# A change to a kernel

A Trainium2 kernel in raw Bass. Each change is traced through the code before it is run; then its result is given, and at the end why.

## The inputs

The reference program's inputs, by name, type and shape:

~~~text
x: float32 [1250, 512]
src: int32 [41250]
dst: int32 [41250]
edge_attr_8: float32 [41250, 8]
L0_gnn_ln_g: float32 [512]
L0_gnn_ln_b: float32 [512]
L0_gnn_Wq: float32 [512, 512]
L0_gnn_bq: float32 [512]
L0_gnn_Wk: float32 [512, 512]
L0_gnn_bk: float32 [512]
L0_gnn_Wv: float32 [512, 512]
L0_gnn_bv: float32 [512]
L0_gnn_W1: float32 [512, 512]
L0_gnn_b1: float32 [512]
L0_gnn_W2: float32 [512, 512]
L0_gnn_b2: float32 [512]
L0_mix_Wq: float32 [512, 512]
L0_mix_bq: float32 [512]
L0_mix_Wk: float32 [512, 512]
L0_mix_bk: float32 [512]
L0_mix_Wv: float32 [512, 512]
L0_mix_bv: float32 [512]
L0_mix_Wp: float32 [512, 512]
L0_mix_bp: float32 [512]
~~~

## The kernel

This version passes the check below. Parts that the changes do not touch are left out, as marked.

~~~python
import concourse.bass as bass
from concourse import mybir
from contextlib import ExitStack
F32 = mybir.dt.float32
BF16 = mybir.dt.bfloat16
I32 = mybir.dt.int32
U32 = mybir.dt.uint32
ALU = mybir.AluOpType
ACT = mybir.ActivationFunctionType
AX = mybir.AxisListType
N, D, H = 1250, 512, 8
HD = D // H
E = 41250
P = 128
NT = 10
NP = NT * P
LAST = N - (NT - 1) * P
KC = D // P
PIECES = ((0, 4), (4, 4), (8, 2))
HV = HD + 1
SCALE = HD ** -0.5
EPS = 1e-5
RNE = 12582912.0
QL = 125
CJ = 15
NCH = 22
CE = QL * CJ
HALO = 65
WIN = HALO + CJ
RING = 11
THIRDS = ((0, 6), (6, 15), (15, NCH))
X = 110
COLS = N + X
CELLS = NP * COLS
FAR = 4.0e6
EMPTY = 1.2345678
BIG = 2.0 ** 126
FLOOR = -9.0e37
SLOTS = 16
AHEAD = tuple(57 * k + 85 for k in range(NCH))
EDGE = tuple(min(a, N) for a in AHEAD[:-1]) + (COLS,)
PARTS = tuple(-(-(b - a) // 57) for a, b in zip((0,) + EDGE, EDGE))
GROUPS = ((0, 512), (512, 512), (1024, COLS - 1024))
READY = (10, 19, 22)
NW = 3 * NT
NU = NW * 4
GT = E // QL
SW = D + 2 * H
# ... lines 49 to 55 stand in the diff
def cols_of(j):
    return min(sum(PIECES[j]) * P, N) - PIECES[j][0] * P
def blocks(g):
    d0, n = GROUPS[g]
    return ((0, P, 8), (P, LAST, 9), (N - d0, X, None)) if g == 2 else tuple((i * P, P, d0 // P + i) for i in range(4))
def on_act(u):
    return u % 4 in ODD_ON_ACT[u // 4 // NT]
def laid(u, hh):
    return u > 5 and (u % 4, hh) in OVER_MASK[u // 4 // NT] and not partly_written(USE_OF["s", u, hh] - NB)
def partly_written(r):
    return USES[r][0] == "t" and rows_of(USES[r][1] // 4 % NT) < P
def lay_order(d):
    late = d // 2 >= 2 * NT
    if d % 2:
        order = ((1, 0), (0, 0), (0, 1), (1, 1))
    else:
        order = ((0, 0), (0, 1), (1, 1)) if late else ((1, 1), (0, 0), (0, 1))
# ... lines 73 to 78 stand in the diff
    def __init__(self, eng, sem):
        self.eng, self.sem, self.n = eng, sem, 0
    def inc(self, instruction):
        instruction.then_inc(self.sem, 1)
        self.n += 1
    def link(self, instruction):
        self.inc(instruction)
        self.eng.wait_ge(self.sem, self.n)
K_BEHIND = {("q", 1, 1): 0, ("k", 1, 0): 1, ("k", 1, 2): 2, ("v", 4): 3, ("v", 6): 4, ("v", 7): 5,
            ("q", 2, 3): 6, ("k", 2, 3): 7, ("v", 9): 8, ("mq", 0, 1): 9}
TAU = [("x", 0, k) for k in range(KC)] + [("x", 1, k) for k in range(KC)] + [("k", 0)]
TAU += [("x", 2, k) for k in range(KC)] + [("k", t) for t in range(1, NT)]
TAU_OF = {what: i for i, what in enumerate(TAU)}
PROJ = [("w1t", m) for m in range(KC)] + [("w12", m) for m in range(KC)] + [("parts",), ("ball",)]
for _j, (_t0, _n) in enumerate(PIECES):
    PROJ += [("q", _j, m) for m in range(KC)] + [("k", _j, m) for m in range(KC)] + [("v", _t0 + i) for i in range(_n)]
for _j, (_t0, _n) in enumerate(PIECES):
    if _j < 2:
        PROJ += [("mq", _j, m) for m in range(KC)]
    for i in range(_n):
        PROJ += [("mk", _t0 + i), ("mv", _t0 + i)]
        if _t0 + i == 0:
            PROJ += [("brow",)]
PROJ += [("mq", 2, 0), ("mq", 2, 1), ("den", 0), ("kvt",), ("mq", 2, 2), ("mq", 2, 3)] + [("kvw", k) for k in range(KC)]
PROJ += [("den", 1), ("den", 2)] + [("my", t) for t in range(NT - 1)]
PROJ_OF = {what: i for i, what in enumerate(PROJ)}
USES = []
for _d in range(ND + 4):
    _w, _q = _d // 2, _d % 2
    if _d < ND:
        USES += [("s",) + x for x in four(_d)]
    if _q == 0 and 2 * NT <= _w - 2 < NW - 1:
        USES += [("r", _w - 2)]
    if _q == 1 and NT <= _w - 1 < NW:
        USES += [("f", _w - 1)]
    if _d == ND + 1:
        USES += [("r", NW - 1)]
    if _q == 1 and 2 * NT <= _w - 2 < NW:
        USES += [("y", _w - 2)]
    if _q == 1 and 2 * NT <= _w + 1 < NW:
        USES += [("l", _w + 1)]
    if 1 <= _d <= ND:
        USES += [("t",) + x for x in four(_d - 1)]
USE_OF = {what: i for i, what in enumerate(USES)}
LAID = [x for d in range(ND) for x in lay_order(d)]
LAID_OF = {x: i for i, x in enumerate(LAID)}
def gps_layer(nc, x, src, dst, w_edge, ln_g, ln_b, Wq, bq, Wk, bk, Wv, bv, W1, b1, W2, b2,
              mWq, mbq, mWk, mbk, mWv, mbv, mWp, mbp, out):
    ctx = ExitStack()
    with ctx:
        ctx.enter_context(nc.allow_non_contiguous_dma(reason="columns of biases; rows of edges"))
        def sb(name, shape, dt=F32):
            return ctx.enter_context(nc.sbuf_tensor(name, shape, dt))
        def sem(name):
            return ctx.enter_context(nc.semaphore(name))
        def dram(name, shape):
            return nc.dram_tensor(name, shape, F32).ap()
        w_tab = dram("w_tab", [CELLS, H])
        kv_rows = dram("kv_rows", [N, 2 * D])
        q_rows = dram("q_rows", [NP, D])
        state = dram("state", [NP, SW])
        XRES = sb("XRES", [P, NT, D])
        KT = sb("KT", [P, KC, COLS])
        QT = sb("QT", [P, KC, NP])
        V = sb("V", [P, NT, D])
        QMN = sb("QMN", [P, KC * NP])
        pay = sb("pay", [P, RING, CJ, H])
        idx = sb("idx", [P, NCH, CJ], U32)
        oc = sb("oc", [QL, NCH, CJ])
        dc = sb("dc", [QL, NCH, CJ])
        AR = sb("AR", [P, 21568 - KC * X])
        ident = sb("ident", [P, P])
        identb = sb("identb", [P, P], BF16)
        ztile = sb("ztile", [P, 57 * H])
        tri = sb("tri", [QL, QL])
        ones = sb("ones", [QL, P])
        iota = sb("iota", [P, P])
        lane = sb("lane", [P, 1])
        limits = sb("limits", [P, NCH])
        bias_row = [sb(f"bias_row{i}", [P, D]) for i in range(3)]
# ... lines 159 to 225 left out
        same = QMN[0:QL, 3040:3520].bitcast(BF16).rearrange("p (j h) -> p j h", j=CJ)
# ... lines 227 to 238 left out
        sW, dW = ([to[0:QL, m, 4 * P:4 * P + (b - a) * WIN].bitcast(I32).rearrange("p (k w) -> p k w", w=WIN)
                   for m, (a, b) in enumerate(THIRDS)] for to in (QT, KT))
# ... lines 241 to 246 left out
        PT = [[[half[2 * i + hh] for hh in range(2)] for i in range(4)] for half in (wide, wide, narrow)]
# ... lines 248 to 250 left out
        ws = [sets, sets, [tight[0], tight[1], sets[2], tight[2]]]
        KVx = [ar(10240 + 1024 * i, 1024) for i in range(3)]
        pen = [ar(14192 + 256 * i, 256).bitcast(BF16) for i in range(2)]
# ... lines 254 to 276 left out
        g_new = ar(20032, SW, QL)
        g_o, g_d, g_wi = (ar(20560 + i, 1, QL).bitcast(U32) for i in range(3))
        g_rec = ar(20563, H)
        g_init = ar(20571, SW)
        bank = [ctx.enter_context(nc.psum_tensor(f"bank{i}", [P, 512], F32)) for i in range(8)]
        s_const = sem("consts_ready")
        s_zt = sem("empty_tile_ready")
        s_pad = sem("pads_ready")
        s_edges = [sem(f"edges_loaded{i}") for i in range(3)]
        s_win = sem("first_windows_loaded")
        s_x = [sem(f"x_loaded{j}") for j in range(3)]
        s_xb = sem("x_loaded_first_half")
        s_xpad = sem("x_padded")
        s_col = sem("columns_loaded")
        s_colp = sem("columns_turned")
        s_cols = sem("columns_ready")
        s_row = sem("rows_loaded")
        s_w4 = [sem(f"weights_loaded{i}") for i in range(4)]
        s_mk_l, s_mv_l, s_mp_l, s_w1_l, s_w2_l = (sem(n) for n in (
            "mk_loaded", "mv_loaded", "mp_loaded", "w1_loaded", "w2_loaded"))
        s_empty = [sem(f"emptied{i}") for i in range(4)]
        s_pay = [sem(f"weights_of_edges{i}") for i in range(4)]
        s_idx = sem("cells_ready")
        s_sc = [sem(f"scattered{i}") for i in range(2)]
        s_lists = sem("losers_listed")
        s_wx = sem("loser_weights")
        s_xs = sem("losers_scattered")
        s_tot = sem("loser_totals")
        s_base = sem("loser_bases")
        s_hot = sem("loser_slots_ready")
        s_xdp = sem("loser_destinations")
        s_xd = sem("loser_index_ready")
        s_viol = sem("violations_ready")
        s_flagp = sem("violations_summed")
        s_flag = sem("flag_ready")
        s_chk = sem("weights_to_check_loaded")
        s_ck = sem("windows_read")
        s_kvx = [sem(f"loser_rows_loaded{i}") for i in range(3)]
        s_d, s_a, s_p = sem("dve_chain"), sem("act_chain"), sem("pool_chain")
        s_mvr = sem("moments_ready")
        s_sq1 = sem("root1_ready")
        s_v2 = sem("var2_ready")
        s_sq2 = sem("root2_ready")
        s_r2 = sem("gain2_ready")
        s_r2p = sem("gain2_spread")
        s_r2b = sem("gain2_row_ready")
        s_xn = sem("normed")
        s_res = sem("residual_ready")
        s_tt = sem("transposed")
        s_ta = sem("transposes_taken")
        s_td = sem("inputs2_ready")
        s_pr = sem("projected")
        s_pf = [sem(f"projection_taken{i}") for i in range(4)]
        s_bp = sem("biases_folded")
        s_fq = sem("query_parts_copied")
        s_fk = sem("key_parts_copied")
        s_fr = sem("value_parts_copied")
        s_be = sem("biases_ready")
        s_krow = sem("k_rows_staged")
        s_kvst = [sem(f"kv_rows_stored{i}") for i in range(2)]
        s_vst = sem("v_rows_stored")
        s_mqn = sem("mix_q_min")
        s_mqe = sem("mix_q_parts")
        s_qm = sem("mix_q_ready")
        s_mkn = sem("mix_k_min")
        s_mke = sem("mix_k_exp")
        s_km = sem("mix_k_ready")
        s_kv = sem("mix_kv_summed")
        s_kve = sem("mix_kv_ready")
        s_z = sem("mix_z_ready")
        s_zs = sem("mix_z_spread")
        s_zm = sem("mix_q_scaled")
        s_kw = sem("mix_weights_moved")
        s_ly = sem("last_mix_ready")
        s_la = sem("last_mix_added")
        s_wl = [sem(f"tile_loaded{i}") for i in range(2)]
        s_laid = sem("mask_laid")
        s_pen = sem("mask_ready")
        s_s = [sem(f"scores_ready{i}") for i in range(4)]
        s_bk = [sem(f"bank_read{i}") for i in range(NB)]
        s_nm = sem("shift_ready")
        s_exp = sem("exp_ready")
        s_t = sem("probs_transposed")
        s_pv = sem("values_summed")
        s_vfa = sem("first_values_kept")
        s_vfd = sem("values_merged")
        s_df = sem("shift_change_ready")
        s_fo = sem("shift_factor_ready")
        s_r = sem("inverse_ready")
        s_fp = sem("factor_spread")
        s_rb = sem("inverse_copied")
        s_rp = sem("inverse_spread")
        s_y = sem("y_ready")
        s_var = sem("var_ready")
        s_sqr = sem("root_ready")
        s_fin = sem("final_ready")
        s_out = sem("out_stored")
        s_lg = sem("final_gain_ready")
        s_o = sem("final_normed")
        s_ol = sem("last_rows_normalised")
        s_g0 = sem("general_rows_ready")
        s_gl = sem("general_edges_loaded")
        s_gq = sem("general_q_stored")
        s_g1 = sem("general_edges_taken")
        s_gg = sem("general_rows_gathered")
        s_gp = sem("general_products_ready")
        s_g2 = sem("general_weighted")
        s_g3 = sem("general_shifted")
        s_ga = sem("general_exp_ready")
        s_g4 = sem("general_weights_ready")
        s_g5 = sem("general_state_ready")
        s_gw = sem("general_state_stored")
        s_gf = sem("general_state_loaded")
        s_g6 = sem("general_values_ready")
        s_g7 = sem("general_added")
        s_gd = sem("general_dve_chain")
        s_kxp = sem("loser_k_transposed")
        block = ctx.enter_context(nc.Block())
        wv = lambda a: a.rearrange("(k p) n -> p k n", p=P)
        colv = lambda a: a.rearrange("(k p) -> p k", p=P)
        def view(ap, offset, dims):
            return bass.AP(tensor=ap.tensor, offset=offset, ap=[list(d) for d in dims])
        def scattered(eng, k):
            for i in range(2):
                n = (k + 1 - i) // 2
                if n > 0:
                    eng.wait_ge(s_sc[i], 16 * CJ * n)
        def taken(eng, what):
            r = PROJ_OF[what]
            eng.wait_ge(s_pf[r % 4], r // 4 + 1)
        def use(what):
            return bank[USE_OF[what] % NB][:, :]
        def turned(a, u):
            w = u // 4
            nb, r = len(blocks(w // NT)), rows_of(w % NT)
            return a[:, 0:nb * P] if r == P else a[:, 0:nb * P].rearrange("p (b q) -> p b q", b=nb)[:, :, 0:r]
        def read(what):
            return s_bk[USE_OF[what] % NB]
        def free(eng, what):
            r = USE_OF[what]
            if r >= NB:
                eng.wait_ge(s_bk[r % NB], r // NB)
        def gone(eng, what):
            r = USE_OF[what]
            eng.wait_ge(s_bk[r % NB], r // NB + 1)
        @block.sync
        def _(sp):
            tabz = w_tab.rearrange("(p r c) h -> p r (c h)", p=P, r=NT)
            wq = w_edge.rearrange("(k q j) h -> k q j h", k=NCH, q=QL)
            def load_windows(i):
                a, b = THIRDS[i]
                for e, to in ((src, sW), (dst, dW)):
                    sp.dma_start(to[i][:, :, :], view(e, CE * a - HALO, ((CJ, QL), (CE, b - a), (1, WIN)))).then_inc(s_edges[i], 16)
            def load_first_chunk():
                sp.wait_ge(s_pad, 2)
                for e, to in ((src, sW), (dst, dW)):
                    sp.dma_start(to[0][5:QL, 0, :], view(e, 5 * CJ - HALO, ((CJ, QL - 5), (1, WIN)))).then_inc(s_edges[0], 16)
                    for q in range(5):
                        sp.dma_start(to[0][q:q + 1, 0, HALO - CJ * q:WIN], view(e, 0, ((1, 1), (1, CJ * (q + 1))))).then_inc(s_edges[0], 16)
            def empty(k):
                if k == 0:
                    sp.wait_ge(s_zt, 1)
                if k >= 4:
                    sp.wait_ge(s_empty[k % 4], emptied(k - 4))
                a = EDGE[k - 1] if k else 0
                n = (EDGE[k] - a) * H
# ... lines 443 to 471 left out
            def load_tile(w):
                g, c = w // NT, w % NT
                d0, n = GROUPS[g]
# ... lines 475 to 487 left out
            def store_last():
                for c in range(FIN[1][0], NT):
                    r = rows_of(c)
# ... lines 491 to 507 left out
        def _(pool):
            pool.memset(ztile[:, :], EMPTY).then_inc(s_zt, 1)
            pool.memset(ident[:, :], 0.0).then_inc(s_const, 1)
# ... lines 511 to 515 left out
            pool.affine_select(out=ident[:, :], in_=ident[:, :], compare_op=ALU.not_equal, fill=1.0,
# ... lines 517 to 551 left out
            def general():
# ... lines 553 to 562 left out
                pc = Count(pool, s_p)
                def wait_apart(semaphore, value):
                    pool.wait_ge(semaphore, value)
                    pool.wait_ge(pc.sem, pc.n)
                    pc.inc(pool.tensor_tensor(out=idle[0:1, 0:1], in0=ones[0:1, 0:1], in1=ones[0:1, 0:1], op=ALU.add))
                pc.inc(pool.memset(idle[0:1, 0:1], 0.0))
# ... lines 569 to 613 left out
        def _(act):
            ch = Count(act, s_a)
# ... lines 616 to 626 left out
            for i, a in enumerate((ln_g, ln_b, bq, bk, mbq, b1, b2, mbp)):
# ... lines 628 to 666 left out
            def k_rows(t):
                tau = TAU_OF["k", t]
                r = rows_of(t)
# ... lines 670 to 708 left out
            for i, a in enumerate((bv, mbk, mbv)):
# ... lines 710 to 755 left out
            for j, (t0, n) in enumerate(PIECES):
# ... lines 757 to 784 left out
            def exps(u):
                w, p = u // 4, u % 4
                g, c = w // NT, w % NT
                n = GROUPS[g][1]
                act.wait_ge(s_nm, u + 1)
                for hh in range(2):
                    act.activation(ws[g][u % 4][hh][:, 0:n], ws[g][u % 4][hh][:, 0:n], ACT.Exp, bias=nmx[:, u % 4, hh:hh + 1],
                                   accum_out=DG[g][:, c, 2 * p + hh:2 * p + hh + 1]).then_inc(s_exp, 1)
            def lay_mask(u, hh):
                w = u // 4
                n = GROUPS[w // NT][1]
                act.wait_ge(s_pen, w + 1)
                free(act, ("s", u, hh))
                act.activation(use(("s", u, hh))[:, 0:n], pen[w % 2][:, 0:n], ACT.Copy).then_inc(s_laid, 1)
            def probs(u, hh):
                g = u // 4 // NT
                act.wait_ge(s_t, 2 * u + hh + 1)
                if u >= 4:
                    act.wait_ge(s_pv, u - 3)
                act.activation(turned(PT[g][u % 4][hh], u), turned(use(("t", u, hh)), u), ACT.Copy).then_inc(read(("t", u, hh)), 1)
# ... lines 805 to 818 left out
            def loser_k(w):
                act.wait_ge(s_kxp, w - 2 * NT + 1)
                act.activation(KT[:, :, N:COLS], use(("l", w))[:, 0:KC * X].rearrange("p (k n) -> p k n", k=KC), ACT.Copy).then_inc(read(("l", w)), 1)
# ... lines 822 to 879 left out
        def _(pe):
            mm = nc.tensor.matmul
            def spread(j):
# ... lines 883 to 886 left out
                for i in range(n):
                    last = nc.tensor.transpose(bank[6][:, i * P:(i + 1) * P], r2[:, t0 + i:t0 + i + 1].to_broadcast([P, P]), ident[:, :])
# ... lines 889 to 892 left out
            def transpose_x(j):
                t0, n = PIECES[j]
                pe.wait_ge(s_xn, t0 + n)
                for k in range(KC):
                    tau = TAU_OF["x", j, k]
                    take(tau)
                    for i in range(n):
                        last = nc.tensor.transpose(bank[tau % 2][:, i * P:(i + 1) * P], ta[:, i, k * P:(k + 1) * P], ident[:, :])
# ... lines 901 to 906 left out
            def parts(b, c, w):
                for k in range(KC):
                    last = mm(b[32 * k:32 * k + 32, :], cols[:, c, k:k + 1].to_broadcast([P, 32]), w[:, k, :], start=True, stop=True)
# ... lines 910 to 915 left out
            def fold_sum(i):
                pe.wait_ge((s_fq, s_fk)[i], 1)
                for m in range(KC):
                    last = mm(bank[7][:, m:m + 1], folds[i][:, m * P:(m + 1) * P], fourth[:, 0:1], start=True, stop=True)
# ... lines 920 to 924 left out
            def fold_row_sum():
                pe.wait_ge(s_fr, 1)
                mm(bank[7][:, :], fourth[:, 0:1].to_broadcast([P, P]), folds[0], start=True, stop=True).then_inc(s_bp, 1)
            def qk(what, j, w, ms, src_t):
                n = cols_of(j)
                for m in ms:
                    b = proj((what, j, m))
                    for k in range(KC):
                        last = mm(b[:, 0:n], w[:, k, m * P:(m + 1) * P], src_t(k), start=(k == 0), stop=(k == KC - 1))
# ... lines 934 to 942 left out
            def row_proj(what, t, w, src_t):
                b = proj((what, t))
                r = rows_of(t)
                for k in range(KC):
                    last = mm(b[0:r, :], src_t(k)[:, 0:r], w[:, k, :], start=(k == 0), stop=(k == KC - 1))
# ... lines 948 to 950 left out
            def k_rows(t):
                tau = TAU_OF["k", t]
                r = rows_of(t)
# ... lines 954 to 956 left out
                for k in range(KC):
                    last = nc.tensor.transpose(bank[tau % 2][0:r, k * P:(k + 1) * P], KT[:, k, t * P:t * P + r], ident[:, :])
                last.then_inc(s_tt, 1)
            def w12(m):
                b = proj(("w12", m))
                for k in range(KC):
                    if m == 0:
                        taken(pe, ("w1t", k))
                    last = mm(b[:, :], W1T[:, k, m * P:(m + 1) * P], sW2[:, k, :], start=(k == 0), stop=(k == KC - 1))
# ... lines 966 to 968 left out
            for m in range(KC):
                b = proj(("w1t", m))
                for i in range(KC):
                    last = nc.tensor.transpose(b[:, i * P:(i + 1) * P], sW1[:, i, m * P:(m + 1) * P], ident[:, :])
# ... lines 973 to 977 left out
            nc.tensor.transpose(bank[7][:, 32:32 + 8 * KC], crow, ident[0:8 * KC, 0:8 * KC]).then_inc(s_colp, 1)
# ... lines 979 to 987 left out
            for m in range(KC):
                last = mm(b[:, m:m + 1], ball[:, m * P:(m + 1) * P], fourth[:, 0:1], start=True, stop=True)
            last.then_inc(s_pr, 1)
            fold_sum(0)
            for j, (t0, n) in enumerate(PIECES):
# ... lines 993 to 1008 left out
            def loser_bases():
                pe.wait_ge(s_tot, 1)
                mm(bank[7][0:QL, 0:NT], tri[:, :], tot, start=True, stop=True)
                mm(bank[7][:, 16:16 + NT], ones[:, :], tot, start=True, stop=True).then_inc(s_base, 1)
            def loser_columns():
                pe.wait_ge(s_hot, 1)
                for s in range(SLOTS):
                    last = mm(bank[7][0:X, 32:32 + NT], oneslot[:, s, :], dmx[:, :, s], start=(s == 0), stop=(s == SLOTS - 1))
                last.then_inc(s_xdp, 1)
            def loser_flag():
                pe.wait_ge(s_viol, 1)
                pe.wait_ge(s_xd, 1)
                mm(bank[7][0:1, 64:65], viol[:, 0:1], ones[:, 0:1], start=True, stop=True).then_inc(s_flagp, 1)
            pe.wait_ge(s_w4[3], 16)
            def kv_sum(t):
                r = rows_of(t)
# ... lines 1025 to 1029 left out
                for k in range(KC):
                    at = (k % 2) * 2 * HV
                    if t == 0:
                        last = mm(bank[6 + k // 2][:, at:at + 2 * HV], KM[t % 2][0:r, k * P:(k + 1) * P],
                                  VM[t % 2][0:r, 2 * k:2 * k + 2, :], start=(k % 2 == 0), stop=False, skip_group_check=True)
                    else:
                        for a in range(2):
                            last = mm(bank[6 + k // 2][64 * a:64 * a + 64, at + HV * a:at + HV * a + HV], KM[t % 2][0:r, k * P + 64 * a:k * P + 64 * a + 64],
                                      VM[t % 2][0:r, 2 * k + a, :], start=False, stop=(t == NT - 1), skip_group_check=True)
                last.then_inc(s_kv, 1)
            def den(j):
                t0, n = PIECES[j]
                b = proj(("den", j))
                for k in range(KC):
                    last = mm(b[32 * k:32 * k + 32, 0:cols_of(j)], ksE[:, k, :], QM[:, k, t0 * P:t0 * P + cols_of(j)], start=True, stop=True)
                last.then_inc(s_pr, 1)
            def spread_z(j):
                t0, n = PIECES[j]
                pe.wait_ge(s_z, j + 1)
                for k in range(KC):
                    if j:
                        pe.wait_ge(s_zm, KC * (j - 1) + k + 1)
                    mm(bank[(0, 1, 6, 7)[k]][:, 0:cols_of(j)], pick[32 * k:32 * k + 32, :], zR[32 * k:32 * k + 32, t0 * P:t0 * P + cols_of(j)],
                       start=True, stop=True).then_inc(s_zs, 1)
            def bias_spread():
                b = proj(("brow",))
                taken(pe, ("ball",))
                for m in range(KC):
                    last = nc.tensor.transpose(b[:, m * P:(m + 1) * P], ballc[:, m:m + 1].to_broadcast([P, P]), ident[:, :])
                last.then_inc(s_pr, 1)
            pe.wait_ge(s_ta, TAU_OF["x", 2, KC - 1] + 1)
            for j, (t0, n) in enumerate(PIECES):
# ... lines 1062 to 1076 left out
            pe.wait_ge(s_kve, 1)
            pe.wait_ge(s_qm, KC * 2)
            den(0)
            b = proj(("kvt",))
            for k in range(KC):
                last = nc.tensor.transpose(b[:, k * P:(k + 1) * P], kvBD[:, k, :], ident[:, :])
            last.then_inc(s_pr, 1)
            qk("mq", 2, sMq, (2, 3), last_q)
            spread_z(0)
            pe.wait_ge(s_mp_l, 16)
            taken(pe, ("kvt",))
            for k in range(KC):
                b = proj(("kvw", k))
                mm(b[:, :], kvT[:, k, :], sMp[:, k, :], start=True, stop=True).then_inc(s_pr, 1)
            den(1)
            pe.wait_ge(s_qm, KC * 3)
            den(2)
            for k in range(KC):
                taken(pe, ("kvw", k))
            for t in range(NT - 1):
                pe.wait_ge(s_zm, KC * (t // 4 + 1))
                row_proj("my", t, KVW, lambda k: QM[:, k, t * P:(t + 1) * P])
                if t in (1, 2):
                    spread_z(t)
            def banks_left(pair):
                for i in pair:
                    pe.wait_ge(s_pf[i], (len(PROJ) + 3 - i) // 4)
            def general():
                banks_left(range(4))
                for c in range(NT):
                    if c:
                        pe.wait_ge(s_g0, c + 1)
                    for k in range(KC):
                        last = nc.tensor.transpose(bank[0][:, k * P:(k + 1) * P], QT[:, k, c * P:(c + 1) * P], ident[:, :])
                    last.then_inc(s_gp, 1)
                pe.wait_ge(s_g0, NT + 1)
                with pe.Fori(0, GT) as i:
                    pe.wait_ge(s_g1, i + 1)
                    mm(bank[0][0:QL, 0:QL], g_of.to_broadcast([QL, QL]), ident[0:QL, 0:QL], start=True, stop=True).then_inc(s_gp, 1)
                    pe.wait_ge(s_g2, i + 1)
                    for h in range(H):
                        last = mm(bank[1 + h // 4][0:QL, (h % 4) * QL:(h % 4 + 1) * QL], g_ws[:, h:h + 1].to_broadcast([QL, QL]), ident[0:QL, 0:QL], start=True, stop=True)
                    last.then_inc(s_gp, 1)
                    pe.wait_ge(s_g4, i + 1)
                    mm(bank[3][0:QL, :], g_eq, g_r[:, H:H + D], start=True, stop=True)
                    mm(bank[4][0:QL, 0:H], g_eq, g_r[:, 0:H], start=True, stop=True).then_inc(s_gp, 1)
                with pe.Fori(0, NT) as i:
                    pe.wait_ge(s_g6, i + 1)
                    for k in range(KC):
                        last = nc.tensor.transpose(bank[0][:, k * P:(k + 1) * P], g_prod[:, k * P:(k + 1) * P], ident[:, :])
                    last.then_inc(s_gp, 1)
                    pe.wait_ge(s_ga, i + GT + 1)
                    for k in range(KC):
                        last = mm(bank[1][:, :], g_q[:, k * P:(k + 1) * P], W12[:, k, :], start=(k == 0), stop=(k == KC - 1))
                    last.then_inc(s_gp, 1)
                    pe.wait_ge(s_g7, i + 1)
            pe.wait_ge(s_flag, 1)
            with pe.If(pe.value_load(flag[0:1, 0:1], min_val=0, max_val=P) > 0):
                general()
            def scores(d):
                w, q = d // 2, d % 2
                g, c = w // NT, w % NT
                d0, n = GROUPS[g]
                if g == 2 and q == 0:
                    gone(pe, ("l", w))
                for p in (2 * q, 2 * q + 1):
                    u = 4 * w + p
                    over = [laid(u, hh) for hh in range(2)]
                    bs = [use(("s", u, hh)) for hh in range(2)]
                    qs = [QT[64 * hh:64 * hh + 64, p, c * P:(c + 1) * P] for hh in range(2)]
                    if u in (1, 2):
                        banks_left((2 * u - 2, 2 * u - 1))
                    for hh in range(2):
                        if over[hh]:
                            pe.wait_ge(s_laid, LAID_OF[u, hh] + 1)
                        else:
                            free(pe, ("s", u, hh))
                    for hh in range(2):
                        last = mm(bs[hh][:, 0:n], qs[hh], KT[64 * hh:64 * hh + 64, p, d0:d0 + n], start=not over[hh], stop=over[hh], skip_group_check=over[hh])
                        if over[hh]:
# ... lines 1157 to 1172 stand in the diff
                    free(pe, ("t", u, hh))
                    bl = blocks(g)
                    for i, (a, rws, _) in enumerate(bl):
                        last = mm(use(("t", u, hh))[0:rws, i * P:i * P + r], ws[g][u % 4][hh][0:r, a:a + rws], ident[0:r, 0:r],
                                  start=(i == 0), stop=(i == len(bl) - 1), is_transpose=True)
                    last.then_inc(s_t, 1)
            def values(u):
                w, p = u // 4, u % 4
                g, c = w // NT, w % NT
                r = rows_of(c)
                for hh in range(2):
                    gone(pe, ("t", u, hh))
                if u == 0:
                    pe.wait_ge(s_la, 1)
                if p == 0 and w >= 1:
                    if w - 1 < NT:
                        pe.wait_ge(s_vfa, w)
                    else:
                        pe.wait_ge(s_vfd, w - NT)
                bl = blocks(g)
                for i, (a, rws, t) in enumerate(bl):
                    for hh in range(2):
                        h = 2 * p + hh
                        v = V[0:rws, t, h * HD:(h + 1) * HD] if t is not None else KVx[c % 3][0:rws, D + h * HD:D + (h + 1) * HD]
                        last = mm(bank[7][64 * hh:64 * hh + 64, p * P:p * P + r], v, PT[g][u % 4][hh][0:rws, i * P:i * P + r],
                                  start=(i == 0), stop=(i == len(bl) - 1))
                last.then_inc(s_pv, 1)
            def turn(f, b, done):
                for p in range(KC):
                    last = mm(b[:, p * P:(p + 1) * P], f[:, p * P:(p + 1) * P], ident[:, :],
                              start=(p == 0), stop=(p == KC - 1), is_transpose=True)
                last.then_inc(done, 1)
            def factor(w):
                pe.wait_ge(s_fo, w - NT + 1)
                free(pe, ("f", w))
                turn(fo, use(("f", w)), s_fp)
            def inverse(w):
                pe.wait_ge(s_rb, w - 2 * NT + 1)
                free(pe, ("r", w))
                turn(te_last if w == NW - 1 else te, use(("r", w)), s_rp)
            def ffn(w):
                gone(pe, ("r", w))
                free(pe, ("y", w))
                for k in range(KC):
                    last = mm(use(("y", w)), (tb_last if w == NW - 1 else tb)[:, k * P:(k + 1) * P], W12[:, k, :], start=(k == 0), stop=(k == KC - 1))
                last.then_inc(s_y, 1)
            def loser_k(w):
                c = w - 2 * NT
                pe.wait_ge(s_kvx[c % 3], 16 * (c // 3 + 1))
                free(pe, ("l", w))
                for k in range(KC):
                    last = mm(use(("l", w))[:, k * X:(k + 1) * X], KVx[c % 3][0:X, k * P:(k + 1) * P], ident[0:X, 0:X],
                              start=(k == 0), stop=(k == KC - 1), is_transpose=True)
                last.then_inc(s_kxp, 1)
            for d in range(ND + 4):
                w, q = d // 2, d % 2
                if d < ND:
                    scores(d)
                if d == 1:
                    last_mix()
                if q == 0 and 2 * NT <= w - 2 < NW - 1:
                    inverse(w - 2)
                if q == 1 and NT <= w - 1 < NW:
                    factor(w - 1)
                if d == ND + 1:
                    values(NU - 2)
                    values(NU - 1)
                    inverse(NW - 1)
                if q == 1 and 2 * NT <= w - 2 < NW:
                    ffn(w - 2)
                if q == 1 and 2 * NT <= w + 1 < NW:
                    loser_k(w + 1)
                if 1 <= d <= ND:
                    transposes(d - 1)
                if 2 <= d <= ND:
                    values(2 * d - 4)
                    values(2 * d - 3)
        @block.vector
        def _(dve):
            ch = Count(dve, s_d)
# ... lines 1253 to 1275 left out
            def order_checks():
                for i, (c, d, op) in enumerate(((HALO - 1, WIN - 1, ALU.is_lt), (0, CJ, ALU.is_equal))):
                    for m, (a, b) in enumerate(THIRDS):
# ... lines 1279 to 1286 left out
            def place_checks():
                ch.link(v.tensor_tensor(dtmp, dc[:, :, :], limits[0:QL, :].unsqueeze(2).to_broadcast([QL, NCH, CJ]), ALU.is_ge))
                ch.link(v.tensor_reduce(viol[:, 3:4], dtmp, AX.XY, ALU.max))
                for i in range(2):
                    ch.link(v.tensor_reduce(viol[:, 4 + i:5 + i], dc[:, READY[i]:NCH, :], AX.XY, ALU.min))
                    ch.link(v.tensor_scalar(viol[:, 4 + i:5 + i], viol[:, 4 + i:5 + i], float(GROUPS[i + 1][0]), None, ALU.is_lt))
            def moments(j):
                t0, n = PIECES[j]
                dve.wait_ge(s_xb if j == 0 else s_x[j], 32 if j == 2 else 16)
                for t in range(t0, t0 + n):
# ... lines 1297 to 1299 left out
                    ch.inc(v.bn_aggr(MV[:, t, :], stat[:, :]))
# ... lines 1301 to 1347 left out
            def take_v(t):
                r = PROJ_OF["v", t]
                dve.wait_ge(s_pr, r + 1)
                n = rows_of(t)
                v.tensor_tensor(V[0:n, t, :], bank[2 + r % 4][0:n, :], bias_row[0][0:n, :], ALU.add).then_inc(s_pf[r % 4], 1)
            dve.wait_ge(s_const, 14)
            v.tensor_copy(identb[:, :], ident[:, :])
            ch.link(v.tensor_reduce(fourth[:, :], ident[:, :].rearrange("p (k h) -> p h k", k=KC)[:, 0:H, :], AX.X, ALU.add))
# ... lines 1356 to 1469 left out
            def mix_k(t):
                r = PROJ_OF["mk", t]
                dve.wait_ge(s_pr, r + 1)
                n = rows_of(t)
# ... lines 1474 to 1513 left out
            for b in range(2):
                got = bank[6 + b][:, 0:4 * HV].rearrange("p (k c) -> p k c", k=2)
                for a in range(2):
                    q = slice(64 * a, 64 * a + 64)
# ... lines 1518 to 1521 left out
            def mask(w):
                n = GROUPS[w // NT][1]
                dve.wait_ge(s_wl[w % 2], 16 * (w // 2 + 1))
                v.tensor_scalar(pen[w % 2][:, 0:n], Wt[w % 2][:, 0:n, 0], EMPTY, -BIG, ALU.is_equal, ALU.mult).then_inc(s_pen, 1)
# ... lines 1526 to 1547 left out
            for t in range(NT - 1):
                r = PROJ_OF["my", t]
                dve.wait_ge(s_pr, r + 1)
                n = rows_of(t)
# ... lines 1552 to 1556 left out
            def general():
                gc = Count(dve, s_gd)
                heads = lambda a: a.rearrange("p (h d) -> p h d", h=H)
                over = lambda a: a.unsqueeze(2).to_broadcast([QL, H, HD])
                ch2 = Count(dve, s_g0)
                v.memset(g_init[:, 0:H], FLOOR)
                ch2.inc(v.memset(g_init[:, H:SW], 0.0))
                for c in range(NT):
# ... lines 1565 to 1567 left out
                    ch2.inc(v.tensor_copy(g_q, bank[0][:, :]))
# ... lines 1569 to 1605 left out
                gc.link(v.tensor_scalar(pen[0], Wt[0][:, 0:GROUPS[0][1], 0], EMPTY, -BIG, ALU.is_equal, ALU.mult))
# ... lines 1607 to 1622 left out
            def weighted(u, hh):
                w, p = u // 4, u % 4
                g, c = w // NT, w % NT
                n = GROUPS[g][1]
                h = 2 * p + hh
                if u >= 4:
                    dve.wait_ge(s_t, 2 * u - 7 + hh)
                dve.wait_ge(s_s[2 * (u % 2) + hh], u // 2 + 1)
                v.tensor_tensor_reduce(out=ws[g][u % 4][hh][:, 0:n], in0=use(("s", u, hh))[:, 0:n], in1=Wt[w % 2][:, 0:n, h],
                                       scale=1.0, scalar=MX[g - 1][:, c, h:h + 1] if g else FLOOR, op0=ALU.mult, op1=ALU.max,
                                       accum_out=MX[g][:, c, h:h + 1]).then_inc(read(("s", u, hh)), 1)
            def last_mix():
                r = rows_of(NT - 1)
# ... lines 1636 to 1643 left out
            def odd_probs(u):
                g = u // 4 // NT
                dve.wait_ge(s_t, 2 * u + 2)
                if u >= 4:
                    dve.wait_ge(s_pv, u - 3)
                v.tensor_copy(turned(PT[g][u % 4][1], u), turned(use(("t", u, 1)), u)).then_inc(read(("t", u, 1)), 1)
# ... lines 1650 to 1654 left out
            def denominators(w):
                g, c = w // NT, w % NT
                dve.wait_ge(s_fo, w - NT + 1)
                dve.wait_ge(s_exp, 8 * (w + 1))
# ... lines 1659 to 1664 left out
            def rescaled(w):
# ... lines 1666 to 1670 left out
                v.tensor_tensor(to, use(("f", w)), num[:, c, :], ALU.mult).then_inc(read(("f", w)), 1)
# ... lines 1672 to 1678 left out
            def scaled(w):
# ... lines 1680 to 1682 left out
                v.tensor_tensor(tb_last if w == NW - 1 else tb, use(("r", w)), tm, ALU.mult).then_inc(read(("r", w)), 1)
            def added(w):
                c = w - 2 * NT
                dve.wait_ge(s_y, c + 1)
                v.tensor_tensor(XRES[:, c, :], use(("y", w)), XRES[:, c, :], ALU.add).then_inc(read(("y", w)), 1)
# ... lines 1688 to 1690 left out
            def gains(b):
                c0, n = FIN[b]
                t = slice(c0, c0 + n)
# ... lines 1694 to 1697 left out
            def centred(b):
                c0, n = FIN[b]
                t = slice(c0, c0 + n)
# ... lines 1701 to 1706 left out
            def bits(b):
                c0, n = FIN[b]
                t = slice(c0, c0 + n)
# ... lines 1710 to 1714 left out
                four = lambda a: a.rearrange("p t (a b) -> p t a b", b=16)
                ch.link(v.tensor_tensor(four(ht), four(ht), down16[:, :].unsqueeze(1).unsqueeze(1).to_broadcast([P, n, 3, 16]), ALU.mult))
                v.tensor_tensor(dg[:, :, 8:9], dg[:, :, 6:7], dg[:, :, 7:8], ALU.mult)
                ch.link(v.tensor_reduce(dg[:, :, 0:3], four(ht), AX.X, ALU.max))
# ... lines 1719 to 1818 left out
def kernel(**inputs):
# ... lines 1820 to 1829 left out
    for i, (shape, dtype) in enumerate(_OUTS):
# ... lines 1831 to 1836 left out
~~~

## The check

Each version is built for the chip and then run in the instruction-level simulator with its race detector on. The run must end, and the outputs must be finite and agree with the reference within bounds. A version can fail by a data race, a semaphore race, a deadlock, NaN or inf, wrong values, a read of memory that it has not written, or a refusal by the build. The simulator fills memory that was never written with NaN and refuses most reads of bytes that still belong to an earlier tile.

## Change 1, to the kernel above

~~~diff
--- before.py
+++ after.py
@@ -49,7 +49,7 @@
 ND = NU // 2
 NB = 7
 ODD_ON_ACT = ((2,), (1, 2), ())
-OVER_MASK = (((3, 1), (1, 1), (2, 0), (2, 1)), ((3, 1), (1, 1), (2, 0), (2, 1)), ((2, 0), (2, 1), (3, 1), (0, 0), (1, 0)))
+OVER_MASK = (((1, 0), (1, 1), (2, 0), (2, 1)), ((1, 0), (1, 1), (2, 0), (2, 1)), ((2, 0), (2, 1), (3, 1), (0, 0), (1, 0)))
 FIN = ((0, 8), (8, 2))
 def rows_of(t):
     return LAST if t == NT - 1 else P
@@ -73,6 +73,9 @@
     return [(2 * d + 2 + i, hh) for i, hh in order if d + 1 < ND and laid(2 * d + 2 + i, hh)]
 def four(d):
     return [(2 * d + i // 2, i % 2) for i in range(4)]
+def in_halves(d):
+    t, q = divmod(d + 1, 2)
+    return d > 0 and t < 2 * NT and (q == 0 or t <= NT) and rows_of(d // 2 % NT) == P
 def emptied(k):
     return 16 * sum(PARTS[k % 4:k + 1:4])
 class Count:
@@ -1157,16 +1160,42 @@
                             last.then_inc(s_s[2 * (p % 2) + hh], 1)
                 if q == 0:
                     pe.wait_ge(s_pen, w + 1)
-                for i, (u, hh) in enumerate(four(d)):
-                    if not laid(u, hh):
-                        mm(use(("s", u, hh))[:, 0:n], identb[:, :], pen[w % 2][:, 0:n], start=False, stop=True).then_inc(s_s[i], 1)
+                for p in (2 * q, 2 * q + 1):
+                    u = 4 * w + p
+                    bare = [hh for hh in range(2) if not laid(u, hh)]
+                    if g < 2 and len(bare) == 2:
+                        for a, hh in ((0, 0), (1, 1), (1, 0), (0, 1)):
+                            q64 = slice(64 * a, 64 * a + 64)
+                            last = mm(use(("s", u, hh))[:, 0:n], identb[q64, :], pen[w % 2][q64, 0:n], start=False, stop=(a != hh))
+                            if a != hh:
+                                last.then_inc(s_s[2 * (p % 2) + hh], 1)
+                    else:
+                        for hh in bare:
+                            mm(use(("s", u, hh))[:, 0:n], identb[:, :], pen[w % 2][:, 0:n], start=False, stop=True).then_inc(s_s[2 * (p % 2) + hh], 1)
             def last_mix():
                 r = rows_of(NT - 1)
                 pe.wait_ge(s_kw, KC)
                 for k in range(KC):
                     last = mm(bank[7][0:r, :], QM[:, k, N - r:N], QM[:, k, 0:D], start=(k == 0), stop=(k == KC - 1))
                 last.then_inc(s_ly, 1)
+            def half_transposes(d):
+                g = d // 2 // NT
+                bl = blocks(g)
+                for u in (2 * d, 2 * d + 1):
+                    for hh in range(2):
+                        pe.wait_ge(s_exp, 2 * u + hh + 1)
+                        free(pe, ("t", u, hh))
+                    for i, (a, rws, _) in enumerate(bl):
+                        for j, hh in ((0, 0), (1, 1), (1, 0), (0, 1)):
+                            q64 = slice(64 * j, 64 * j + 64)
+                            last = mm(use(("t", u, hh))[0:rws, i * P + 64 * j:i * P + 64 * j + 64], ws[g][u % 4][hh][q64, a:a + rws], ident[q64, q64],
+                                      start=(i == 0 and j == hh), stop=(i == len(bl) - 1 and j != hh), is_transpose=True)
+                            if i == len(bl) - 1 and j != hh:
+                                last.then_inc(s_t, 1)
             def transposes(d):
+                if in_halves(d):
+                    half_transposes(d)
+                    return
                 g, r = d // 2 // NT, rows_of(d // 2 % NT)
                 for u, hh in four(d):
                     pe.wait_ge(s_exp, 2 * u + hh + 1)
~~~

### Trace

1. The diff, hunk by hunk.
- `OVER_MASK` for groups 0 and 1: (3,1) leaves and (1,0) enters. It touches `laid`, `LAID`, `LAID_OF`, `s_laid` and the score banks.
- `in_halves(d)`: a new build-time predicate.
- Mask loop in `scores`: two bare heads in groups 0 and 1 get four 64-row matmuls. It touches `identb`, `pen`, two score banks and `s_s`.
- `half_transposes`: 64-row transposes from `ws` and `ident` into the ("t",u,hh) banks. It waits on `s_exp` and `s_bk` and increments `s_t`.
- `transposes` takes that path when `in_halves(d)` holds.

2. Does the new laid set appear in `LAID`? Odd d uses `((1, 0), (0, 0), (0, 1), (1, 1))` with u = 2d+2+i. For d=3, u is 8 or 9, so u=9 yields (9,0) and then (9,1). Even d uses (1,1),(0,0),(0,1). For d=2, u=6 yields (6,0),(6,1), and (7,1) is no longer laid. Each laid pair therefore has a `LAID_OF` entry, which PE waits for with `LAID_OF[u, hh] + 1`. The ACT loop that calls `lay_mask` is left out. `u > 5` already gives it empty lists, and group 2 already gives it (1,0) first.

3. Does a mask laid in (1,0) meet set `has_written` bits? The score matmul uses start=False there. In group 0 the uses of step d are s at 8d-4..8d-1 and t(d-1) at 8d..8d+3. For d=4, ("s",9,0) is use 30, and 30-7=23 is ("s",7,1). That use is now bare: its score matmul has start=True over 512 columns and 128 output partitions, so the bits are set. ("s",9,1) is use 31, after use 24, which is ("t",4,0). That is a transpose of d=2, now in halves, whose bits step 7 checks. A predecessor with 98 rows is excluded by `partly_written`. In group 1 an f step has 9 uses, and (1,0) of the step after it follows f, whose `turn` writes all 512 columns. The bits are set in each case.

4. Can the (1,0) lay block ACT forever? In group 0 it waits for `weighted(2d+1,1)`, which needs `s_s` from `scores(d)` and `s_t` >= 4d-4, both from work PE issued no later than step d. In group 1 it waits for DVE to read f(w-1), which needs `s_fo` and `factor(w-1)`. The ACT placement is left out. In a steady group 2 odd step the uses are s×4, f, y, l, t×4, eleven in all, so the next (0,0) sits at base+11, with its predecessor at base+4 = f. That lay is in the old group 2 set, so an ACT wait on f from the same list already occurs. PE also already waited for f in `scores(d+1)` before issuing its masks. No printed line closes a cycle, though the ACT order stays unseen.

5. Mask matmuls. `out = lhsT.T @ rhs`: with q64 = 0:64, `identb[q64, :]` gives pen rows 0-63 on output rows 0-63 and zero elsewhere. The second half gives rows 64-127. Both have start=False after the score's start=True, so the sum equals the old full identity product. Increments: a=1,hh=0 raises `s_s[2*(p%2)]`, and a=0,hh=1 raises `s_s[2*(p%2)+1]`. The old index i over `four(d)` was 2*(u%2)+hh, the same value. If one head is bare, the else branch increments it once. Laid heads are incremented in the score loop. Every head gets exactly one. Operands are bf16 on both sides, starting at partition 0 or 64, which are legal row tiles.

6. Do two row tiles collide in one bank? The Trainium skill's PSUM page warns that writes from different row tiles into one bank and quadrant at the same time raise a collision. The order is (0,0),(1,1),(1,0),(0,1), as (a,hh). The first two are different tiles in different banks. The third is tile 1 into bank hh0, after the second on the same tile. The TensorE page says matmuls start and end in program order. The first starts no later than the second, and both stream 512 columns, so by the time tile 1 is free for the third, the first has ended its stream. The fourth uses tile 0 in bank hh1, behind the third, which started only after the second had streamed. The overlap is avoided by order and equal length, not by a semaphore. A detector demanding a semaphore between row tiles would object; whether it does is not shown. The preceding score matmul into bank hh0 used row tile 0 (`QT[64 * hh:...]`), and that into hh1 used tile 64, so the first pair continues on the same tiles.

7. Half transposes. `in_halves(d)` needs (d+1)//2 < 20, so d <= 38 and the group is 0 or 1: four blocks, rws=128. Input `ws[q64, a:a+128]` times `ident[q64,q64]` gives [128,64], written at columns i*128+64j. For i=0..3 and j=0,1 that covers 0..511 once each. For hh0 the start comes at j=0, for hh1 at j=1, both first into their bank. The rest find clear bits and overwrite, and an fp32 transpose sets the bits, so step 3's ("t",4,0) predecessor is fully set. Stop and `s_t` fall on j=1 for hh0 and j=0 for hh1, both at i=3. The counts are 2u+1 then 2u+2, as `probs`, `odd_probs` and `weighted` expect. At the block boundary (0,1) of block i precedes (0,0) of block i+1, the same row tile 0. Then (1,1) of block i+1 on tile 1 goes into bank hh1, which (0,1) wrote from tile 0. Is that an overlap? Tile 1 became free after (1,0), which started before (0,1), so (1,1) could start near its tail if only tile occupancy held it. In-order start puts (1,1) behind (0,0) of block i+1, which itself waits for (0,1) on tile 0. The order holds again.

8. Does waiting for both t banks first make a cycle? At step d=5, t(4) holds uses 40..43 with predecessors 33..36: t(3) entries 1..3 and ("s",10,0). Now ("t",9,0) also waits for the read of ("s",10,0). `weighted(10,0)` needs `s_s`, already issued by `scores(5)`, and `s_t` >= 13, which is ("t",6,0) from step 4. Neither needs ("t",9,0). The second exp wait is for `exps(u)`, whose two activations are adjacent with no wait between them. In the even steps of group 1 the predecessors have the same form. Odd steps with f, and tile 9, keep the old path. This closes on the printed dependencies.

9. Is there a reader race? After `s_t`=2u+1, ACT reads bank hh0 while PE writes bank hh1, a different bank, and matmul completion order covers the earlier half. `weighted` reuses `ws[..][hh]` only after `s_t` 2(u-4)+hh+1, which both half reads precede.

10. Forecast. Values, counts, bits and bank predecessors agree. The riskiest new access is the second row tile's write into a bank the other tile has just written, closed by the (0,0),(1,1),(1,0),(0,1) order under in-order matmul start and end. The remaining doubts are the strictness of the detector there and the unprinted ACT order around `lay_mask`. A pass is the likelier outcome.

Verdict before the run: it passes the check (chance of passing: 75 in 100).

### Result

The version failed with a data race.

~~~text
PsumBankConflict: PSUM bank conflict (core 0): PE WRITE(bank0) and the earlier PE WRITE(bank0) both use PSUM bank 0, partitions 0-31, and nothing orders them: the earlier instruction is PE instruction #588 and engine PE is only synchronized with PE instructions through #583. PSUM collision: two Tensor Engine matmuls from different row tiles (stationary operands at SBUF partitions 0 and 64, tiling mode 64x128) write the same PSUM bank quadrant (partitions 0-127 and 0-127) without ordering. The PE array runs different row tiles of one tiling mode concurrently; on trn2 this is NRT error 1004 (PSUM_COLLISION) at 4 or more fp32 columns per matmul and silently wrong sums at 1-2 columns.
Prior Instruction I-4283 :  PE Matmult wait:S[mask_ready]>=1 out=[dt.float32@bank0_set:[[512, 128], [1, 512]]] in=[dt.bfloat16@AR_set+28384:[[42256, 64], [1, 512]], dt.bfloat16@identb_set:[[128, 64], [1, 128]]] start_tensor_calc=False stop_tensor_calc=False tile_size=(64, 128) tile_position=(0, 0) 
Current Instruction I-4285 :  PE Matmult out=[dt.float32@bank0_set:[[512, 128], [1, 512]]] in=[dt.bfloat16@AR_set+2732768:[[42256, 64], [1, 512]], dt.bfloat16@identb_set+8192:[[128, 64], [1, 128]]] start_tensor_calc=False stop_tensor_calc=True tile_size=(64, 128) tile_position=(64, 0)  update:S[scores_ready0]++1
~~~

## Trying a fix

Step 6 names this hazard, then trusts queue order. The message shows that this is not enough: #588 writes bank 0 from `identb` partitions 0-63 (`tile_position=(0, 0)`), and I-4285, the `a=1, hh=0` matmul, writes it from partitions 64-127 while PE is synchronized only through #583. The four-matmul mask loop of the change set this off. The mirrored pair (1,1), (0,1) has the same gap in the other bank. `half_transposes` repeats it within each block and again at every block boundary, where step 7 relies on the same queue order. The repair here makes PE wait on a completion increment before either bank changes row tile. One wait after (1,1) serves both banks. In `half_transposes`, running all matching halves before all crossed ones leaves one change of tile per bank, so one wait per u suffices.

~~~diff
--- before.py
+++ after.py
@@ -360,4 +360,5 @@
         s_nm = sem("shift_ready")
         s_exp = sem("exp_ready")
+        s_half = sem("first_halves_written")
         s_t = sem("probs_transposed")
         s_pv = sem("values_summed")
@@ -1137,4 +1138,5 @@
             with pe.If(pe.value_load(flag[0:1, 0:1], min_val=0, max_val=P) > 0):
                 general()
+            halves = Count(pe, s_half)
             def scores(d):
                 w, q = d // 2, d % 2
@@ -1170,4 +1172,6 @@
                             if a != hh:
                                 last.then_inc(s_s[2 * (p % 2) + hh], 1)
+                            elif hh:
+                                halves.link(last)
                     else:
                         for hh in bare:
@@ -1186,11 +1190,14 @@
                         pe.wait_ge(s_exp, 2 * u + hh + 1)
                         free(pe, ("t", u, hh))
-                    for i, (a, rws, _) in enumerate(bl):
-                        for j, hh in ((0, 0), (1, 1), (1, 0), (0, 1)):
-                            q64 = slice(64 * j, 64 * j + 64)
-                            last = mm(use(("t", u, hh))[0:rws, i * P + 64 * j:i * P + 64 * j + 64], ws[g][u % 4][hh][q64, a:a + rws], ident[q64, q64],
-                                      start=(i == 0 and j == hh), stop=(i == len(bl) - 1 and j != hh), is_transpose=True)
-                            if i == len(bl) - 1 and j != hh:
-                                last.then_inc(s_t, 1)
+                    for pair in (((0, 0), (1, 1)), ((1, 0), (0, 1))):
+                        for i, (a, rws, _) in enumerate(bl):
+                            for j, hh in pair:
+                                q64 = slice(64 * j, 64 * j + 64)
+                                last = mm(use(("t", u, hh))[0:rws, i * P + 64 * j:i * P + 64 * j + 64], ws[g][u % 4][hh][q64, a:a + rws], ident[q64, q64],
+                                          start=(i == 0 and j == hh), stop=(i == len(bl) - 1 and j != hh), is_transpose=True)
+                                if i == len(bl) - 1 and j != hh:
+                                    last.then_inc(s_t, 1)
+                        if pair[0] == (0, 0):
+                            halves.link(last)
             def transposes(d):
                 if in_halves(d):
~~~

Each wait counts an increment on the second bank's matching half; in-order matmul completion covers the first bank too. PE raises and awaits the new semaphore itself, so it cannot block, and later increments follow the wait. Each transpose bank still starts with its only start=True and ends with its `s_t` increment, in the same head order. The residual risks are another row-tile pair, or a slot cycle through left-out ACT or DVE lines. A pass is likelier. Chance of passing: 77 in 100.

The patched version passed the check.

The run confirms that one wait on the completion of (1, 1) orders both banks' changes of row tile; the patched version was not run on a chip. The patch cures the fault, in the masks and in `half_transposes` alike, though neither part was tested alone. It keeps both halved paths and gives up issuing the crossed pairs directly behind the matching ones.

## Why change 1 failed

The Trainium skill's PSUM page gives the rule: different row tiles may not access one bank at the same time, the instruction set does not prevent it, and software must synchronise. Before the change, one full `identb[:, :]` matmul added each bare mask. The skill measures error 1004 or wrong sums for colliding row tiles. Whether this interleaving overlaps on a chip was not run and is unclear.

The trace in hindsight. Step 6 reached the right pair and quoted the right warning, then closed it wrongly: "The overlap is avoided by order and equal length, not by a semaphore." An estimate of streaming time is not an ordering of writes. The TensorE page gives in-order start and end, but also shows row tiles starting about 4 ns apart and running concurrently. The end of a stream is not the end of its writes either, since a drain follows. The printed loop has no PE wait between (0, 0) and (1, 0), which was enough to forecast the failure.

Step 7 repeats the mistake with "The order holds again" for the transposes. Step 10 ranked this access as riskiest but closed it by the same argument. The patched version guards both handoffs with a wait.

To carry over. When a change makes matmuls from different row tiles of one tiling mode write the same quadrant of one PSUM bank, look for a wait that orders the first tile's completion before the second tile's write. Interleaving another bank's matmul and in-order issue do not supply it.
